# A change to a kernel

A Trainium2 kernel in raw Bass. Each change is traced through the code before it is run; then its result is given, and at the end why.

## The inputs

The reference program's inputs, by name, type and shape:

~~~text
L0_attn_X: float32 [32, 256, 128]
L0_attn_Wq: float32 [128, 64]
L0_attn_Wk: float32 [128, 64]
L0_attn_Wv: float32 [128, 128]
L0_ffn_classifier_weight: float32 [40, 128]
L0_ffn_e_score_correction_bias: float32 [40]
L0_ffn_gate_up_proj: float32 [40, 128, 128]
L0_ffn_down_proj: float32 [32, 128, 64]
L1_attn_xk: float32 [4, 128, 128]
L1_attn_xv: float32 [4, 128, 128]
L1_attn_time_decay: float32 [128, 1]
L1_attn_time_first: float32 [128, 1]
L1_attn_time_mix_k: float32 [1, 1, 128]
L1_attn_time_mix_v: float32 [1, 1, 128]
L1_attn_time_mix_r: float32 [1, 1, 128]
L1_attn_Wk: float32 [128, 128]
L1_attn_Wv: float32 [128, 128]
L1_attn_Wr: float32 [128, 128]
L1_attn_Wo: float32 [128, 128]
L1_ffn_q_w: float32 [128, 128]
L1_ffn_k_w: float32 [128, 128]
L1_ffn_v_w: float32 [128, 128]
L1_ffn_out_w: float32 [128, 128]
L1_ffn_gate_w: float32 [128, 128]
L1_ffn_gate_b: float32 [128]
L1_ffn_scale_w: float32 [16, 8]
L1_ffn_n1_g: float32 [128]
L1_ffn_n1_b: float32 [128]
L1_ffn_n2_g: float32 [128]
L1_ffn_n2_b: float32 [128]
L1_ffn_moe_gate_w: float32 [128, 8]
L1_ffn_moe_gate_b: float32 [8]
L1_ffn_w1: float32 [8, 128, 256]
L1_ffn_b1: float32 [8, 256]
L1_ffn_ln_g: float32 [8, 256]
L1_ffn_ln_b: float32 [8, 256]
L1_ffn_w2: float32 [8, 256, 128]
L1_ffn_b2: float32 [8, 128]
L1_ffn_res_scale: float32 [8]
~~~

## The kernel

This version passes the check below. Parts that the changes do not touch are left out, as marked.

~~~python
from contextlib import ExitStack, contextmanager
import concourse.bass as bass
from concourse import mybir
F32 = mybir.dt.float32
F32R = mybir.dt.float32r
BF16 = mybir.dt.bfloat16
I32 = mybir.dt.int32
U32 = mybir.dt.uint32
ALU = mybir.AluOpType
ACT = mybir.ActivationFunctionType
AX = mybir.AxisListType
P = 128
# ... lines 13 to 18 left out
def after(eng, sem, count):
    if isinstance(count, int) and count <= 0:
        return
    eng.wait_ge(sem, count)
# ... lines 23 to 28 left out
class Chain:
    def __init__(self, eng, sem, per, turn=None):
        self.eng, self.sem, self.per, self.turn = eng, sem, per, turn
# ... lines 32 to 39 left out
    def step_apart(self, ins):
        self.step(ins)
        self.eng.sem_inc(self.turn, 1)
# ... lines 43 to 84 left out
class Core:
    def __init__(self, nc, ctx, tiles):
# ... lines 87 to 89 left out
        self.X = sb("X", [P, tiles, D])
        self.stats = sb("stats", [P, tiles, 6])
        self.mean = sb("mean", [P, tiles, 1])
        self.rstd = sb("rstd", [P, tiles, 1])
        self.ident = sb("ident", [P, P])
        self.identb = sb("identb", [P, P], BF16)
def norm_phase(nc, K, name):
    with ExitStack() as c:
# ... lines 98 to 102 left out
        def _(v):
            ch = Chain(v, s["norm_chain"], MOMENT_STEPS + RSQRT_STEPS)
            ch.begin(0)
            st = [K.stats[:, :, i:i + 1] for i in range(6)]
# ... lines 107 to 109 left out
class FfnWeights:
    def __init__(self, nc, K, c, cls_w, down):
        ET, H = cls_w.shape
        ER, _, I = down.shape
        pairs = ER // 2
        sb = lambda nm, s, dt=F32: c.enter_context(nc.sbuf_tensor(nm, s, dt))
        K.ER, K.ET, K.I, K.pairs = ER, ET, I, pairs
        K.wg = [sb(f"wg{k}", [P, ER, I], F32R) for k in "hl"]
        K.wu = [sb(f"wu{k}", [P, ER, I], F32R) for k in "hl"]
        K.wd = sb("wd", [P, pairs, D])
        K.wc = sb("wc", [P, ET])
        K.bias = sb("cls_bias", [P, ET])
def prologue(nc, K, T, W):
    x_dram = T["L0_attn_X"]
    cls_w, cls_b, gate_up, down = (T[f"L0_ffn_{k}"] for k in ("classifier_weight", "e_score_correction_bias", "gate_up_proj", "down_proj"))
    ER, ET, I, pairs, H = K.ER, K.ET, K.I, K.pairs, D
    E, F = W.E, W.F
    T0 = K.tiles * P
    with ExitStack() as c:
# ... lines 129 to 134 left out
        ps = [c.enter_context(nc.psum_tensor(f"ps_w{i}", [P, 4, P], F32)) for i in range(2)]
# ... lines 136 to 147 left out
        def _(sp):
# ... lines 149 to 154 left out
            for i in range(loads):
                sp.dma_start(K.X[:, i * per:(i + 1) * per, :], xs[:, i * per:(i + 1) * per, :]).then_inc(s[f"x_loaded{i}"], 16)
# ... lines 157 to 165 left out
        def _(pool):
            pool.memset(ones[:], 1.0).then_inc(s["ones_set"], 1)
            pool.wait_ge(s["ones_set"], 1)
            pool.affine_select(out=K.ident[:], in_=ones[:], compare_op=ALU.is_equal, fill=0.0, base=0,
                               pattern=[[-1, P]], channel_multiplier=1).then_inc(s["ident_set"], 1)
            pool.wait_ge(s["ident_set"], 1)
            pool.tensor_copy(K.identb[:], K.ident[:])
# ... lines 173 to 193 left out
        def _(pe):
            pe.wait_ge(s["ident_set"], 1)
            for j in range(jobs):
# ... lines 197 to 206 left out
                for i in range(4):
                    if j < ER // 4:
                        m = pe.transpose(ps[j % 2][:, i, :], raw_gu[:, 4 * j + i, :], K.ident[:])
                    elif j < jobs - 1:
                        p = 4 * (j - ER // 4) + i
                        m = pe.transpose(ps[j % 2][:, i, :], raw_d[:, 2 * p:2 * p + 2, :].rearrange("p e f -> p (e f)"), K.ident[:])
                    elif i == 0:
                        m = pe.transpose(ps[j % 2][:, 0, 0:ET], raw_c[:], K.ident[0:ET, 0:ET])
# ... lines 215 to 222 left out
        def _(act):
            act.dma_start(raw_d[:], down.rearrange("e d f -> d e f")).then_inc(s["d_loaded"], 16)
            act.dma_start(K.bias[:], cls_b.rearrange("(a e) -> a e", a=1).to_broadcast([P, ET])).then_inc(s["b_loaded"], 16)
            for j in range(jobs - 1):
                act.wait_ge(s["turned"], j + 1)
                for to, frm in places(0, j):
                    m = act.copy(to, frm)
                m.then_inc(s["high_ready"], 1)
        @block.vector
        def _(v):
# ... lines 233 to 254 left out
            for i in range(loads):
                v.wait_ge(s[f"x_loaded{i}"], 16)
                for t in range(i * per, (i + 1) * per):
                    v.bn_stats(K.stats[:, t, :], K.X[:, t, :])
def l0_ffn(nc, K, name):
    ER, ET, pairs = K.ER, K.ET, K.pairs
    G = 4
    N = G * P
# ... lines 263 to 268 left out
    with ExitStack() as c:
        sb = lambda nm, s, dt=F32: c.enter_context(nc.sbuf_tensor(f"{nm}_{name}", s, dt))
        ps = lambda nm, s, dt=F32: c.enter_context(nc.psum_tensor(f"{nm}_{name}", s, dt))
# ... lines 272 to 275 left out
        wT = sb("wT", [ER, N])
# ... lines 277 to 284 left out
        gated = [sb(f"gated{i}", [P, N]) for i in range(2)]
# ... lines 286 to 290 left out
        s = c.enter_context(semaphores(nc, name, (
# ... lines 292 to 294 left out
            "outT_ready", "out_turned", "y_ready", "out_read", "route_chain", "out_chain", "turn",
# ... lines 296 to 298 left out
        def _(sp):
            for t in range(-1, n):
# ... lines 301 to 307 left out
                if t + 1 < n:
                    sp.wait_ge(s["wT_ready"], t + 2)
                    sp.dma_start(wrow[(t + 1) % 2], wT[:]).then_inc(s["w_stored"], 16)
# ... lines 311 to 321 left out
        def _(pe):
# ... lines 323 to 326 left out
            def body(t, par, prev, cur, nxt):
                for p in range(pairs):
# ... lines 329 to 345 left out
                    if nxt and p == 1:
                        pe.wait_ge(s["xn_ready"], t + 2)
                        after(pe, s["out_read"], t - 1)
                        for j in range(G):
                            m = pe.transpose(pm[:, j * P:(j + 1) * P], xn[1 - par][:, j, :], K.ident[:])
# ... lines 351 to 357 left out
                    if prev and p == 5:
                        pe.wait_ge(s["outT_ready"], t)
                        after(pe, s["logits_read"], t + 2 if nxt else 0)
                        for j in range(G):
                            m = pe.transpose(pm[:, j * P:(j + 1) * P], outT[:, j * P:(j + 1) * P], K.ident[:])
                        m.then_inc(s["out_turned"], 1)
                    if nxt and p == TURN_W:
                        pe.wait_ge(s["w_ready"], t + 2)
                        after(pe, s["out_read"], t if prev else 0)
                        for j in range(G):
                            m = pe.transpose(pm[0:ER, j * P:(j + 1) * P], w[:, j, 0:ER], K.ident[:])
# ... lines 369 to 375 left out
        def _(act):
            def body(t, par, prev, cur, nxt):
                for p in range(pairs):
                    if prev and p == LAG:
                        act.wait_ge(s["down_done"], t * pairs)
                        after(act, s["out_turned"], t - 1)
                        act.copy(outT[:], po[:]).then_inc(s["outT_ready"], 1)
# ... lines 383 to 387 left out
                    if nxt and p == 2:
                        act.wait_ge(s["xn_turned"], t + 2)
                        act.copy(xTh[1 - par][:], pm[:])
                        act.copy(xT[1 - par][:], pm[:]).then_inc(s["xT_ready"], 1)
# ... lines 392 to 394 left out
                    if nxt and p == TURN_W + 1:
                        act.wait_ge(s["w_turned"], t + 2)
                        after(act, s["w_stored"], 16 * (t + 1))
                        act.copy(wT[:], pm[0:ER, :]).then_inc(s["wT_ready"], 1)
            slots(act, n, body)
        @block.vector
        def _(v):
            route = Chain(v, s["route_chain"], 7, s["turn"])
            out = Chain(v, s["out_chain"], 2, s["turn"])
            v.memset(biased[:], BIG).then_inc(s["pad_set"], 1)
            v.wait_ge(s["pad_set"], 1)
            def gate(t, p):
# ... lines 407 to 409 left out
                v.tensor_tensor(gated[p % 2][:], silu[p % 2][:], pu[p % 2][:], ALU.mult).then_inc(s["gated_done"], 1)
            def weigh(t, p):
# ... lines 412 to 415 left out
                v.tensor_tensor(hid[p % HB][:], gated[p % 2][:], wide[p % WIDE][:], ALU.mult).then_inc(s["hid_done"], 1)
# ... lines 417 to 428 left out
            def write(t):
                out.step_apart(v.scalar_tensor_tensor(K.X[:, bass.ds(t * G, G), :], ysum[:], 0.5 * SCALE,
                                                      K.X[:, bass.ds(t * G, G), :], ALU.mult, ALU.add))
            def new_stats(t):
                for j in range(G):
                    m = v.bn_stats(K.stats[:, t * G + j, :], K.X[:, t * G + j, :])
                out.step(m)
                out.end()
            def norm(t, par):
                for j in range(G):
                    m = v.tensor_scalar(xn[par][:, j, :], K.X[:, t * G + j, :], K.mean[:, t * G + j, :],
                                        K.rstd[:, t * G + j, :], ALU.subtract, ALU.mult)
                m.then_inc(s["xn_ready"], 1)
            def center(t):
# ... lines 443 to 445 left out
                route.step(v.tensor_reduce(rmax[:], pl, AX.X, ALU.max))
                v.tensor_tensor(logit[:], pl, rmax[:, :, None].to_broadcast([P, G, ET]),
                                ALU.subtract).then_inc(s["logits_read"], 1)
            def softmax(t):
                v.wait_ge(s["exp_done"], t + 1)
                route.step(v.tensor_reduce(rsum[:], expd[:], AX.X, ALU.add))
# ... lines 452 to 464 left out
            def zero_weight(t, par):
                v.wait_ge(s["w_ready"], t + 1)
                v.sem_inc(s["turn"], 1)
                v.tensor_reduce(zero_w[par][:], w[:, :, ER:ET], AX.X, ALU.add).then_inc(s["zero_ready"], 1)
# ... lines 469 to 498 left out
def l0_attention(nc, K, wq_d, wk_d, wv_d, seq, name):
    DQ = wq_d.shape[1]
    R = seq // P
# ... lines 502 to 504 left out
    with ExitStack() as c:
        sb = lambda nm, s, dt=F32: c.enter_context(nc.sbuf_tensor(f"{nm}_{name}", s, dt))
        ps = lambda nm, s, dt=F32: c.enter_context(nc.psum_tensor(f"{nm}_{name}", s, dt))
# ... lines 508 to 515 left out
        pS, pT, pO = ps("pS", [P, W]), ps("pT", [P, W]), ps("pO", [P, R, D])
        s = c.enter_context(semaphores(nc, name, (
            "w_loaded", "mask_zero", "mask_set", "wq_scaled", "xn_ready", "xn_turned", "xT_ready", "qk_done", "v_done", "qk_ready",
            "v_ready", "scores_done", "masked", "max_ready", "exp_done", "probs_turned", "probsT_ready",
            "out_done", "inv_ready", "x_written", "turn")))
# ... lines 521 to 535 left out
        def _(pe):
            def body(t, par, prev, cur, nxt, pre):
# ... lines 538 to 543 left out
                if prev:
                    pe.wait_ge(s["exp_done"], t)
                    after(pe, s["probsT_ready"], t - 1)
                    for j in range(W // P):
                        m = pe.transpose(pT[:, j * P:(j + 1) * P], probs[:, j * P:(j + 1) * P], K.ident[:])
                    m.then_inc(s["probs_turned"], 1)
                if pre:
                    pe.wait_ge(s["xn_ready"], t + 3)
                    after(pe, s["xT_ready"], t + 2)
                    for j in range(R):
                        m = pe.transpose(px[:, j * P:(j + 1) * P], xn[:, j, :], K.ident[:])
                    m.then_inc(s["xn_turned"], 1)
                if prev:
                    pe.wait_ge(s["probsT_ready"], t)
                    pe.wait_ge(s["v_ready"], t)
                    after(pe, s["x_written"], t - 1)
                    pe.matmul(pO[:, 0, :], probsT[:, 0:P], val[1 - par][:, 0, :], start=True, stop=True)
                    pe.matmul(pO[:, 1, :], probsT[:, P:2 * P], val[1 - par][:, 0, :], start=True, stop=False)
                    pe.matmul(pO[:, 1, :], probsT[:, 2 * P:W], val[1 - par][:, 1, :], start=False,
                              stop=True).then_inc(s["out_done"], 1)
# ... lines 564 to 577 left out
        def _(act):
            def body(t, par, prev, cur, nxt, pre):
                if prev:
                    act.wait_ge(s["probs_turned"], t)
                    after(act, s["out_done"], t - 1)
                    act.copy(probsT[:], pT[:]).then_inc(s["probsT_ready"], 1)
                if pre:
                    act.wait_ge(s["xn_turned"], t + 3)
                    after(act, s["v_done"], t + 1)
                    act.copy(xT[par][:], px[:]).then_inc(s["xT_ready"], 1)
                if cur:
                    act.wait_ge(s["max_ready"], t + 1)
                    after(act, s["probs_turned"], t)
                    after(act, s["inv_ready"], t - 1)
                    act.activation(probs[:, 0:P], sc[:, 0:P], ACT.Exp, bias=nmax[:, 0:1], accum_out=sums[par][:, 0:1])
                    act.activation(probs[:, P:W], sc[:, P:W], ACT.Exp, bias=nmax[:, 1:2],
                                   accum_out=sums[par][:, 1:2]).then_inc(s["exp_done"], 1)
                if nxt:
                    act.wait_ge(s["qk_done"], t + 2)
                    after(act, s["scores_done"], t + 1)
                    act.copy(qk[:], pqk[:]).then_inc(s["qk_ready"], 1)
            slots(act, n, body, ahead=2)
        @block.vector
        def _(v):
            v.wait_ge(s["w_loaded"], 48)
            v.tensor_scalar(wq[:], wq[:], float(DQ) ** -0.5, None, ALU.mult).then_inc(s["wq_scaled"], 1)
            v.wait_ge(s["mask_set"], 1)
            def body(t, par, prev, cur, nxt, pre):
                if pre:
                    after(v, s["xn_turned"], t + 2)
                    for j in range(R):
                        i = (t + 2) * R + j
                        m = v.tensor_scalar(xn[:, j, :], K.X[:, i, :], K.mean[:, i, :], K.rstd[:, i, :],
                                            ALU.subtract, ALU.mult)
                    m.then_inc(s["xn_ready"], 1)
                if cur:
                    v.wait_ge(s["scores_done"], t + 1)
                    after(v, s["exp_done"], t)
                    v.tensor_tensor(sc[:], pS[:], mask[:], ALU.add).then_inc(s["masked"], 1)
                    v.wait_ge(s["masked"], t + 1)
                    v.tensor_reduce(nmax[:, 0:1], sc[:, 0:P], AX.X, ALU.max, negate=True)
                    v.tensor_reduce(nmax[:, 1:2], sc[:, P:W], AX.X, ALU.max, negate=True).then_inc(s["max_ready"], 1)
                if prev:
                    v.wait_ge(s["exp_done"], t)
                    after(v, s["x_written"], t - 1)
                    v.reciprocal(rinv[:], sums[1 - par][:]).then_inc(s["inv_ready"], 1)
                    v.wait_ge(s["inv_ready"], t)
                    v.wait_ge(s["out_done"], t)
                    for j in range(R):
                        i = (t - 1) * R + j
                        m = v.scalar_tensor_tensor(K.X[:, i, :], pO[:, j, :], rinv[:, j:j + 1], K.X[:, i, :], ALU.mult, ALU.add)
                    m.then_inc(s["x_written"], 1)
                    v.wait_ge(s["x_written"], t)
                    v.sem_inc(s["turn"], 1)
                    for j in range(R):
                        v.bn_stats(K.stats[:, (t - 1) * R + j, :], K.X[:, (t - 1) * R + j, :])
                if nxt:
                    v.wait_ge(s["v_done"], t + 2)
                    after(v, s["out_done"], t)
                    v.tensor_copy(val[1 - par][:], pv[:]).then_inc(s["v_ready"], 1)
            slots(v, n, body, ahead=2)
def rwkv(nc, K, T, seq, name):
    R = seq // P
    n = K.tiles // R
    CLAMP, KEPS = 60.0, 1e-8
    with ExitStack() as c:
        sb = lambda nm, s, dt=F32: c.enter_context(nc.sbuf_tensor(f"{nm}_{name}", s, dt))
        ps = lambda nm, s, dt=F32: c.enter_context(nc.psum_tensor(f"{nm}_{name}", s, dt))
        raw = sb("raw", [P, 4, P])
        wT = sb("wT", [P, 4, P])
        mix, omix = sb("mix", [P, 3]), sb("omix", [P, 3])
        tdec, first, decay = sb("tdec", [P, 1]), sb("first", [P, 1]), sb("decay", [P, 1])
        decays = sb("decays", [P, seq])
        xn = sb("xn", [P, R, D])
        xs = [sb(f"xs{i}", [P, seq + 1]) for i in range(2)]
        wnow, wbefore = sb("wnow", [P, 3, P]), sb("wbefore", [P, 3, P])
        kmin, kv = sb("kmin", [P, seq]), sb("kv", [P, seq])
        kc, th, o = ([sb(f"{k}{i}", [P, seq]) for i in range(2)] for k in ("kc", "th", "o"))
        sk, skv = sb("sk", [P, seq + 1]), sb("skv", [P, seq + 1])
        den, num = sb("den", [P, seq]), sb("num", [P, seq])
        gated = [sb(f"gated{i}", [P, seq]) for i in range(2)]
        inv1, inv2, near = sb("inv1", [P, P]), sb("inv2", [P, P]), sb("near", [P, P])
        denk = [sb(f"denk{i}", [P, seq]) for i in range(2)]
        keps, nmean = sb("keps", [P, 1]), sb("nmean", [P, K.tiles, 1])
        pkv = [ps(f"pkv{i}", [P, 2, seq]) for i in range(2)]
        px, pr, pO, pw = ps("px", [P, seq]), ps("pr", [P, seq]), ps("pO", [P, R, D]), ps("pw", [P, 4, P])
        s = c.enter_context(semaphores(nc, name, (
            "loaded", "w_turned", "w_ready", "setup", "set_chain", "xn_ready", "xn_turned", "xs_ready",
            "w_mixed", "proj_done", "kmin_ready", "kc_ready", "th_ready", "chain", "kv_ready", "o_ready", "out_done",
            "x_written", "turn", "shift_set", "den_ready", "denk_ready", "gated", "inv_chain", "o2_ready")))
        block = c.enter_context(nc.Block())
        @block.sync
        def _(sp):
            for i, w in enumerate(("Wk", "Wv", "Wr", "Wo")):
                sp.dma_start(raw[:, i, :], T[f"L1_attn_{w}"]).then_inc(s["loaded"], 16)
            for i, w in enumerate(("k", "v", "r")):
                sp.dma_start(mix[:, i:i + 1], T[f"L1_attn_time_mix_{w}"].rearrange("a b c -> c (a b)")).then_inc(s["loaded"], 16)
            sp.dma_start(tdec[:], T["L1_attn_time_decay"]).then_inc(s["loaded"], 16)
            sp.dma_start(first[:], T["L1_attn_time_first"]).then_inc(s["loaded"], 16)
        LOADS = 16 * 9
        @block.tensor
        def _(pe):
            pe.wait_ge(s["loaded"], LOADS)
            for i in range(4):
                m = pe.transpose(pw[:, i, :], raw[:, i, :], K.ident[:])
            m.then_inc(s["w_turned"], 1)
            def body(t, par, prev, cur, nxt, pre):
                if nxt:
                    if isinstance(t, int) and t == -1:
                        pe.wait_ge(s["w_mixed"], 1)
                    pe.wait_ge(s["xs_ready"], t + 2)
                    after(pe, s["kv_ready"], t)
                    after(pe, s["th_ready"], t + 1)
                    x = xs[1 - par]
                    for i, to in enumerate((pkv[1 - par][:, 0, :], pkv[1 - par][:, 1, :], pr[:])):
                        pe.matmul(to, wnow[:, i, :], x[:, 1:seq + 1], start=True, stop=False)
                        m = pe.matmul(to, wbefore[:, i, :], x[:, 0:seq], start=False, stop=True)
                    m.then_inc(s["proj_done"], 1)
                if pre:
                    pe.wait_ge(s["xn_ready"], t + 3)
                    after(pe, s["xs_ready"], t + 2)
                    for j in range(R):
                        m = pe.transpose(px[:, j * P:(j + 1) * P], xn[:, j, :], K.ident[:])
                    m.then_inc(s["xn_turned"], 1)
                if prev:
                    pe.wait_ge(s["o_ready"], t)
# ... lines 704 to 710 stand in the diff
        def _(act):
            act.wait_ge(s["loaded"], LOADS)
            act.activation(tdec[:], tdec[:], ACT.Exp).then_inc(s["set_chain"], 1)
            act.wait_ge(s["set_chain"], 1)
            act.activation(decay[:], tdec[:], ACT.Exp, scale=-1.0)
            act.activation(first[:], first[:], ACT.Exp).then_inc(s["setup"], 1)
            act.wait_ge(s["w_turned"], 1)
            act.copy(wT[:, 0:3, :], pw[:, 0:3, :])
            act.activation(wT[:, 3, :], pw[:, 3, :], ACT.Copy, scale=0.5).then_inc(s["w_ready"], 1)
            act.wait_ge(s["shift_set"], 2)
            def body(t, par, prev, cur, nxt, pre):
                if pre:
                    after(act, s["xn_turned"], t + 2)
                    for j in range(R):
                        i = (t + 2) * R + j
                        m = act.activation(xn[:, j, :], K.X[:, i, :], ACT.Identity, bias=nmean[:, i, :], scale=K.rstd[:, i, :])
                    m.then_inc(s["xn_ready"], 1)
                if cur:
                    act.wait_ge(s["den_ready"], t + 1)
                    after(act, s["o_ready"], t - 1)
                    after(act, s["o2_ready"], t - 1)
                    act.activation(denk[par][:], den[:], ACT.Identity, bias=keps[:]).then_inc(s["denk_ready"], 1)
                if nxt:
                    act.wait_ge(s["proj_done"], t + 2)
                    after(act, s["gated"], t)
                    act.activation(th[1 - par][:], pr[:], ACT.Tanh, scale=0.5).then_inc(s["th_ready"], 1)
                    act.wait_ge(s["kmin_ready"], t + 2)
                    act.activation(kc[1 - par][:], kmin[:], ACT.Exp).then_inc(s["kc_ready"], 1)
                if pre:
# ... lines 740 to 745 stand in the diff
            v.memset(keps[:], KEPS).then_inc(s["shift_set"], 1)
            v.scalar_tensor_tensor(nmean[:], K.mean[:], -1.0, K.rstd[:], ALU.mult, ALU.mult).then_inc(s["shift_set"], 1)
            for i in range(2):
                v.memset(xs[i][:, 0:1], 0.0)
            v.memset(sk[:, 0:1], 0.0)
            v.memset(skv[:, 0:1], 0.0)
            v.wait_ge(s["loaded"], LOADS)
            v.tensor_scalar(omix[:], mix[:], -1.0, 1.0, ALU.mult, ALU.add)
            v.wait_ge(s["setup"], 1)
            v.tensor_copy(decays[:], decay[:].to_broadcast([P, seq])).then_inc(s["set_chain"], 1)
            v.wait_ge(s["set_chain"], 2)
            v.wait_ge(s["w_ready"], 1)
            for i in range(3):
                v.tensor_scalar(wnow[:, i, :], wT[:, i, :], mix[:, i:i + 1], None, ALU.mult)
                m = v.tensor_scalar(wbefore[:, i, :], wT[:, i, :], omix[:, i:i + 1], None, ALU.mult)
            m.then_inc(s["w_mixed"], 1)
            ch = Chain(v, s["chain"], 3)
            def body(t, par, prev, cur, nxt, pre):
                if cur:
                    ch.begin(t)
                    after(v, s["o_ready"], t)
                    v.wait_ge(s["kc_ready"], t + 1)
                    v.tensor_tensor_scan(sk[:, 1:seq + 1], decays[:], kc[par][:], 0.0, ALU.mult, ALU.add)
                    v.tensor_tensor(kv[:], kc[par][:], pkv[par][:, 1, :], ALU.mult).then_inc(s["kv_ready"], 1)
                    v.wait_ge(s["kv_ready"], t + 1)
                    after(v, s["denk_ready"], t)
                    v.scalar_tensor_tensor(den[:], kc[par][:], first[:], sk[:, 0:seq], ALU.mult, ALU.add).then_inc(s["den_ready"], 1)
                    ch.step(v.tensor_tensor_scan(skv[:, 1:seq + 1], decays[:], kv[:], 0.0, ALU.mult, ALU.add))
                if nxt:
                    v.wait_ge(s["proj_done"], t + 2)
                    after(v, s["kc_ready"], t + 1)
                    v.tensor_scalar(kmin[:], pkv[1 - par][:, 0, :], CLAMP, None, ALU.min).then_inc(s["kmin_ready"], 1)
                if cur:
                    ch.step(v.scalar_tensor_tensor(num[:], kv[:], first[:], skv[:, 0:seq], ALU.mult, ALU.add))
                    v.wait_ge(s["th_ready"], t + 1)
                    after(v, s["o2_ready"], t - 1)
                    v.scalar_tensor_tensor(gated[par][:], th[par][:], 1.0, num[:], ALU.add, ALU.mult).then_inc(s["gated"], 1)
                    v.wait_ge(s["denk_ready"], t + 1)
                    ch.step(v.reciprocal(inv1[:], denk[par][:, 0:P]))
                    v.wait_ge(s["gated"], t + 1)
                    after(v, s["out_done"], t - 1)
# ... lines 787 to 797 stand in the diff
        @block.gpsimd
        def _(pool):
            ch = Chain(pool, s["inv_chain"], 10)
            half = slice(P, 2 * P)
            def body(t, par):
                pool.wait_ge(s["denk_ready"], t + 1)
                after(pool, s["o2_ready"], t)
                d = denk[par][:, half]
                ch.begin(t)
                ch.step(pool.tensor_scalar(inv2[:].bitcast(I32), d.bitcast(I32), -1.0, RECIPROCAL_SEED, ALU.mult, ALU.add))
                for _ in range(3):
                    ch.step(pool.tensor_tensor(near[:], d, inv2[:], ALU.mult))
                    ch.step(pool.tensor_scalar(near[:], near[:], -1.0, 2.0, ALU.mult, ALU.add))
                    ch.step(pool.tensor_tensor(inv2[:], near[:], inv2[:], ALU.mult))
                pool.wait_ge(s["gated"], t + 1)
                after(pool, s["out_done"], t - 1)
                pool.tensor_tensor(o[par][:, half], gated[par][:, half], inv2[:], ALU.mult).then_inc(s["o2_ready"], 1)
                ch.end()
            for t in range(n):
                body(t, t % 2)
HEADS_A_GROUP = 4
ROWS = P // HEADS_A_GROUP
def l1_ffn(nc, K, T, W, seq, name, out=None):
    with ExitStack() as c:
        Y = c.enter_context(nc.sbuf_tensor(f"Y_{name}", [P, K.tiles, TOKEN_ROW], F32))
        l1_attention(nc, K, Y, T, seq, name + "a")
        norm_phase(nc, K, name + "n")
        l1_experts(nc, K, Y, T, W, name + "e", out)
def l1_attention(nc, K, Y, T, seq, name):
    H, HD = T["L1_ffn_scale_w"].shape
    R = seq // P
    assert R == 2 and H * HD == D and 3 * HD < ROWS
    n = K.tiles // R
    HG = HEADS_A_GROUP
    NG = H // HG
    HH = H // 2
    USED = 3 * HD
    LAST = P - 1
    WEIGH_SLOTS = (6, 11, 14)
    PB = 8
    SM = float(HD) ** -0.5
    QC, KC, ZC, VC = 0, D, 2 * D, 2 * D + H
    WIDTH = 3 * D + H
    BAND_DMAS, ROW_DMAS = 16 * HG, 16
    with ExitStack() as c:
        sb = lambda nm, s, dt=F32: c.enter_context(nc.sbuf_tensor(f"{nm}_{name}", s, dt))
        ps = lambda nm, s, dt=F32: c.enter_context(nc.psum_tensor(f"{nm}_{name}", s, dt))
        wall = sb("wall", [P, WIDTH])
        wo, wgate, gb = sb("wo", [P, D]), sb("wgate", [P, D]), sb("gb", [P, 1])
        sw, swq = sb("sw", [P, H, HD]), sb("swq", [P, H, HD])
        xn, xT, th, qs = sb("xn", [P, R, D]), sb("xT", [P, seq]), sb("th", [P, R, H]), sb("qs", [P, R, H, HD])
        qrow, krow = sb("qrow", [P, R, H, ROWS]), sb("krow", [P, R, H, ROWS])
        qT = [sb(f"qT{i}", [P, NG // 2, seq], F32R) for i in range(2)]
        qD = [sb(f"qD{i}", [P, NG, HG, seq], F32R) for i in range(2)]
        kT = [sb(f"kT{i}", [P, NG, seq], F32R) for i in range(2)]
        vnew = sb("vnew", [P, R, D])
        va = [sb(f"va{i}", [P, R, H, ROWS]) for i in range(2)]
        nmax = sb("nmax", [P, R, H])
        mrow = [sb(f"mrow{i}", [HH, seq], F32R) for i in range(2)]
        probs = [sb(f"probs{i}", [P, 2, seq]) for i in range(PB)]
        av = [sb(f"av{i}", [P, NG // 2, seq]) for i in range(2)]
        rden, on, onT = sb("rden", [P, R, HH]), sb("on", [P, R, D]), sb("onT", [P, seq])
        tg, og = sb("tg", [P, seq]), sb("og", [P, seq])
        p1 = [ps(f"p1{i}", [P, R, seq]) for i in range(2)]
        p2 = [ps(f"p2{i}", [P, 2, seq]) for i in range(2)]
        pav = ps("pav", [P, NG // 2, seq])
        pA = ps("pA", [P, R, 2 * seq])
        pC = ps("pC", [P, 2 * seq])
        s = c.enter_context(semaphores(nc, name, (
            "loaded", "set_chain", "w_set", "rows_zeroed", "y_formed", "va_ready", "pturn", "xn_ready", "xn_turned", "xT_ready", "proj_done", "v_ready",
            "qs_ready", "qhi_ready", "qlo_ready", "klo_ready", "kq_turned", "kT_ready", "qT_ready", "qD_loaded0", "qD_loaded1",
            "smax_done", "nmax_done", "nmax_turned", "mrow_ready", "max_loaded0", "max_loaded1",
            "scores_done", "exp_done", "av_done", "av_ready", "av_turned", "rden_ready", "on_ready", "on_turned",
            "onT_ready", "gate_done", "tg_ready", "og_ready", "attn_done", "y_written", "turn")))
        block = c.enter_context(nc.Block())
        LOADS = 16 * 7
        @block.sync
        def _(sp):
            sp.dma_start(wall[:, QC:QC + D], T["L1_ffn_q_w"]).then_inc(s["loaded"], 16)
            sp.dma_start(wall[:, KC:KC + D], T["L1_ffn_k_w"]).then_inc(s["loaded"], 16)
            sp.dma_start(wall[:, VC:VC + D], T["L1_ffn_v_w"]).then_inc(s["loaded"], 16)
            sp.dma_start(wo[:], T["L1_ffn_out_w"]).then_inc(s["loaded"], 16)
# ... lines 880 to 896 left out
        def _(pool):
# ... lines 898 to 904 left out
            def max_rows(t, par, half):
                pool.wait_ge(s["mrow_ready"], 2 * t + half + 1)
                pool.sem_inc(s["pturn"], 1)
# ... lines 908 to 910 left out
            def body(t, par, prev, cur, nxt, pre):
                if nxt:
                    pool.wait_ge(s["v_ready"], t + 2)
                    after(pool, s["av_done"], H * t)
                    pool.sem_inc(s["pturn"], 1)
                    pool.tensor_copy(va[1 - par][:, :, :, 0:HD],
                                     vnew[:].rearrange("p r (h d) -> p r h d", h=H)).then_inc(s["va_ready"], 1)
                if pre:
                    pool.wait_ge(s["xn_ready"], t + 3)
                    pool.sem_inc(s["pturn"], 1)
                    pool.tensor_copy(Y[:, bass.ds((t + 2) * R, R), 0:D], xn[:]).then_inc(s["y_formed"], 1)
# ... lines 922 to 927 left out
        def _(pe):
# ... lines 929 to 947 left out
            def turn_rows(half):
                for r in range(R):
                    for g in range(2):
                        f = slice((2 * half + g) * HG, (2 * half + g + 1) * HG)
                        o = slice(g * seq + r * P, g * seq + (r + 1) * P)
                        pe.transpose(pA[:, 0, o], krow[:, r, f, :], K.ident[:])
                        m = pe.transpose(pA[:, 1, o], qrow[:, r, f, :], K.ident[:])
                m.then_inc(s["kq_turned"], 1)
            def turn_max(t, half):
                pe.wait_ge(s["nmax_done"], H * t + HH * (half + 1))
                for r in range(R):
                    m = pe.transpose(pC[0:HH, r * P:(r + 1) * P], nmax[:, r, HH * half:HH * (half + 1)], K.ident[:])
# ... lines 960 to 974 left out
            def turn_av(t, half):
                pe.wait_ge(s["av_ready"], 2 * t + half + 1)
                for r in range(R):
                    for g in range(2):
                        o = (r * 2 + g) * P
                        m = pe.transpose(pC[:, o:o + P], av[half][:, g, r * P:(r + 1) * P], K.ident[:])
                m.then_inc(s["av_turned"], 1)
            def body(t, par, prev, cur, nxt, pre):
                for b in range(H):
# ... lines 984 to 998 left out
                    if b == 2 and pre:
# ... lines 1000 to 1002 left out
                        for r in range(R):
                            m = pe.transpose(pA[:, 0, r * P:(r + 1) * P], xn[:, r, :], K.ident[:])
# ... lines 1005 to 1018 left out
                    if b == 6 and prev:
                        pe.wait_ge(s["on_ready"], 2 * t)
                        for r in range(R):
                            m = pe.transpose(pC[:, r * P:(r + 1) * P], on[:, r, :], K.ident[:])
# ... lines 1023 to 1060 left out
        def _(act):
# ... lines 1062 to 1067 left out
            def body(t, par, prev, cur, nxt, pre):
                for b in range(H):
# ... lines 1070 to 1074 left out
                    if b == 0 and nxt:
                        act.wait_ge(s["kq_turned"], 2 * (t + 1) + 2)
                        act.copy(kT[1 - par][:, NG // 2:NG, :], pA[:, 0, :]).then_inc(s["kT_ready"], 1)
                    if b == 2 and cur:
                        act.wait_ge(s["nmax_turned"], 2 * t + 2)
                        after(act, s["max_loaded1"], ROW_DMAS * t)
                        act.copy(mrow[1][:], pC[0:HH, 0:seq]).then_inc(s["mrow_ready"], 1)
                    if b == 2 and pre:
                        act.wait_ge(s["xn_turned"], t + 3)
                        after(act, s["proj_done"], t + 2)
                        act.copy(xT[:], pA[:, 0, 0:seq]).then_inc(s["xT_ready"], 1)
                    if b == 3 and prev:
                        act.wait_ge(s["av_done"], H * t)
                        after(act, s["av_turned"], 2 * (t - 1))
                        act.copy(av[1][:], pav[:]).then_inc(s["av_ready"], 1)
                    if b == 4 and pre:
# ... lines 1091 to 1094 left out
                        for r in range(R):
                            act.copy(krow[:, r, :, 0:2 * HD].rearrange("p h (k d) -> p h k d", k=2).bitcast(F32R),
                                     pA[:, r, KC:KC + D].rearrange("p (h a d) -> p h a d", h=H, a=1).to_broadcast([P, H, 2, HD]))
                        after(act, s["va_ready"], t + 2)
                        act.copy(vnew[:], pA[:, :, VC:VC + D]).then_inc(s["v_ready"], 1)
                    if b == 6 and prev:
                        act.wait_ge(s["on_turned"], t)
                        after(act, s["og_ready"], t - 1)
                        act.copy(onT[:], pC[:, 0:seq]).then_inc(s["onT_ready"], 1)
                    if b == 6 and pre:
                        act.wait_ge(s["qs_ready"], t + 3)
                        act.copy(twice(qrow, 2), qs[:].rearrange("p r (h a) d -> p (r h) a d", a=1).to_broadcast([P, R * H, 2, HD])).then_inc(s["qhi_ready"], 1)
# ... lines 1107 to 1109 left out
                    if b == 9 and pre:
                        act.wait_ge(s["kq_turned"], 2 * (t + 2) + 1)
                        act.copy(kT[par][:, 0:NG // 2, :], pA[:, 0, :]).then_inc(s["kT_ready"], 1)
                    if b == 11 and nxt:
                        act.wait_ge(s["nmax_turned"], 2 * (t + 1) + 1)
                        after(act, s["max_loaded0"], ROW_DMAS * (t + 1))
                        act.copy(mrow[0][:], pC[0:HH, 0:seq]).then_inc(s["mrow_ready"], 1)
                    if b == 12 and cur:
                        act.wait_ge(s["av_done"], H * t + HH)
                        after(act, s["av_turned"], 2 * t - 1 if prev else 0)
                        act.copy(av[0][:], pav[:]).then_inc(s["av_ready"], 1)
            slots(act, n, body, ahead=2)
        @block.vector
        def _(v):
# ... lines 1124 to 1131 left out
            v.tensor_reduce(wall[:, ZC:ZC + H], swq[:], AX.X, ALU.add).then_inc(s["w_set"], 1)
# ... lines 1133 to 1136 left out
            def maxima(t, h):
# ... lines 1138 to 1140 left out
                v.tensor_reduce(nmax[:, :, h], p1[h % 2][:], AX.X, ALU.max, negate=True).then_inc(s["nmax_done"], 1)
# ... lines 1142 to 1156 left out
            def body(t, par, prev, cur, nxt, pre):
                for b in range(H):
                    if nxt:
                        maxima(t + 1, b)
                    if b == 0 and pre:
                        after(v, s["xn_turned"], t + 2)
                        after(v, s["y_formed"], t + 2)
                        for r in range(R):
                            m = v.tensor_scalar(xn[:, r, :], K.X[:, (t + 2) * R + r, :], K.mean[:, (t + 2) * R + r, :],
# ... lines 1166 to 1188 left out
                    if b == 12 and prev:
                        v.wait_ge(s["attn_done"], t)
                        v.wait_ge(s["y_formed"], t)
                        v.tensor_tensor(Y[:, bass.ds((t - 1) * R, R), 0:D], pA[:, 1, 0:seq].rearrange("p (r d) -> p r d", r=R),
                                        Y[:, bass.ds((t - 1) * R, R), 0:D], ALU.add).then_inc(s["y_written"], 1)
                    if b == 14 and prev:
                        v.wait_ge(s["y_written"], t)
                        v.sem_inc(s["turn"], 1)
                        for r in range(R):
                            v.bn_stats(K.stats[:, (t - 1) * R + r, :], Y[:, (t - 1) * R + r, 0:D])
# ... lines 1199 to 1215 left out
        self.earlier, self.ones = sb("earlier", [P, P], BF16), sb("ones", [P, P], BF16)
# ... lines 1217 to 1223 left out
def l1_experts(nc, K, Y, T, W, name, out=None):
# ... lines 1225 to 1236 left out
    with ExitStack() as c:
        sb = lambda nm, s, dt=F32: c.enter_context(nc.sbuf_tensor(f"{nm}_{name}", s, dt))
        ps = lambda nm, s, dt=F32: c.enter_context(nc.psum_tensor(f"{nm}_{name}", s, dt))
# ... lines 1240 to 1253 left out
        owner, before, row = (sb(k, [P, W.blocks]) for k in ("owner", "before", "row"))
        owner_i, row_i = sb("owner_i", [P, W.blocks], I32), sb("row_i", [P, W.blocks], I32)
        own_hot = sb("own_hot", [E, W.blocks])
        par = sb("par", [P, 5, W.blocks])
# ... lines 1258 to 1271 left out
        py = ps("py", [P, Q, D])
        phx = [p[:].rearrange("p q f -> p (q f)") for p in ph]
        s = c.enter_context(semaphores(nc, name, (
# ... lines 1275 to 1279 left out
            "yg_loaded0", "yg_loaded1", "yg_loaded2", "weight_chain", "z_chain", "padded", "py_read", "yn_ready", "yp_ready", "x_written", "x_shifted", "stored", "all_issued")))
# ... lines 1281 to 1285 left out
        def _(pool):
# ... lines 1287 to 1291 left out
            for u in range(n1):
                pool.wait_ge(s["pos_ready"], u + 1)
                for i in range(STARTS[u], STARTS[u] + SIZES[u]):
                    pool.indirect_dma_start(W.sorted, bass.IndirectOffsetOnAxis(pos[:, i:i + 1].bitcast(U32), 0),
                                            Y[:, i, :], None).then_inc(s["scattered"], 16)
            pool.sem_inc(s["all_issued"], 1)
            for k in range(n2):
                pool.wait_ge(s["y_ready"], k + 1)
                for q in range(Q):
                    pool.indirect_dma_start(W.result, bass.IndirectOffsetOnAxis(xb[k % XB][:, q, D:D + 1].bitcast(U32), 0),
                                            yb[k % YB][:, q, :], None).then_inc(s[f"y_out{k % YB}"], 16)
        @block.sync
        def _(sp):
# ... lines 1305 to 1308 left out
            for e in range(E):
                at = sp.value_load(pad_idx[0:1, e:e + 1], min_val=0, max_val=E * W.region + E * P - P)
                sp.dma_start(W.sorted[bass.ds(at, P), :], W.pad_row[:, e, :]).then_inc(s["padded"], 16)
# ... lines 1312 to 1317 left out
            for k in range(n2):
                if k >= XB:
                    sp.wait_ge(s[f"y_out{(k - XB) % YB}"], 16 * Q * ((k - XB) // YB + 1))
                for q in range(Q):
                    at = first_row(k, q) if k else begun[q]
                    sp.dma_start(xb[k % XB][:, q, :], W.sorted[bass.ds(at, P), :]).then_inc(s[f"xb_loaded{k % XB}"], 16)
# ... lines 1324 to 1329 left out
            if out is not None:
                rows = out.rearrange("b (t p) d -> p (b t) d", p=P)
                for u in range(n3):
                    tok = slice(u * G3, (u + 1) * G3)
                    sp.wait_ge(s["x_written"], u + 1)
                    sp.dma_start(rows[:, tok, :], K.X[:, tok, :]).then_inc(s["stored"], 16)
                sp.wait_ge(s["stored"], 16 * n3)
        @block.tensor
        def _(pe):
            def turn(u):
                pe.wait_ge(s["x1_ready"], u + 1)
                after(pe, s["x1T_ready"], u - 1)
                for j in range(SIZES[u]):
                    m = pe.transpose(phx[u % 2][:, j * P:(j + 1) * P], Y[:, STARTS[u] + j, 0:D], K.ident[:])
# ... lines 1344 to 1362 left out
            turn(0)
            for u in range(n1):
                logits(u)
                if u + 1 < n1:
                    turn(u + 1)
# ... lines 1368 to 1381 left out
            def turn_in(k):
                pe.wait_ge(s[f"xb_loaded{k % XB}"], 16 * Q * (k // XB + 1))
                after(pe, s["xT_ready"], k)
                for q in range(Q):
                    m = pe.transpose(px[:, q * P:(q + 1) * P], xb[k % XB][:, q, 0:D], K.ident[:])
                m.then_inc(s["x_turned"], 1)
            def first(k):
# ... lines 1389 to 1391 left out
                for q in range(Q):
                    e = experts[k][q]
                    pe.matmul(ph[k % 2][:, q, :], W.ones3[:], W.b3[:, bass.ds(e, 1), 0:F].rearrange("k a f -> k (a f)"),
                              start=True, stop=False)
                    m = pe.matmul(ph[k % 2][:, q, :], xT[k % 2][:, q * P:(q + 1) * P],
                                  w1[:, bass.ds(e, 1), :].rearrange("p a f -> p (a f)"), start=False, stop=True)
                    if q % 2:
                        m.then_inc(s["h_done"], 1)
            def turn_hidden(k):
                pe.wait_ge(s["hn_ready"], k + 1)
                after(pe, s["gl_ready"], k)
                for q in range(Q):
                    for f in range(FC):
                        m = pe.transpose(pT[:, f, q * P:(q + 1) * P], hn[k % 2][:, q, f * P:(f + 1) * P], K.ident[:])
                m.then_inc(s["h_turned"], 1)
            def second(k):
                pe.wait_ge(s["gl_ready"], k + 1)
                after(pe, s["py_read"], k)
                for q in range(Q):
                    e = experts[k][q]
                    pe.matmul(py[:, q, :], W.ones3[:], W.b3[:, bass.ds(e, 1), F:F + D].rearrange("k a f -> k (a f)"),
                              start=True, stop=False)
                    for f in range(FC):
                        m = pe.matmul(py[:, q, :], gl[k % 2][:, f, q * P:(q + 1) * P],
                                      w2[:, f, bass.ds(e, 1), :].rearrange("p a f -> p (a f)"), start=False, stop=(f == FC - 1))
# ... lines 1417 to 1430 left out
        def _(act):
# ... lines 1432 to 1437 left out
            def turned(u):
                act.wait_ge(s["x1_turned"], u + 1)
                after(act, s["logits_done"], u - 1)
                act.copy(x1T[u % 2][:, 0:SIZES[u] * P], phx[u % 2][:, 0:SIZES[u] * P]).then_inc(s["x1T_ready"], 1)
# ... lines 1442 to 1454 left out
            act.copy(par[:], pT[:, 0, 0:5 * W.blocks].rearrange("p (i b) -> p i b", i=5)).then_inc(s["par_ready"], 1)
            act.wait_ge(s["par_ready"], 1)
            act.activation(first_gelu[:], par[:, 4, 0:1], ACT.Gelu)
            for k in range(-1, n2 + 1):
                if k + 1 < n2:
                    act.wait_ge(s["x_turned"], k + 2)
                    after(act, s["h_done"], k * Q // 2)
                    act.copy(xT[(k + 1) % 2][:], px[:]).then_inc(s["xT_ready"], 1)
# ... lines 1463 to 1478 left out
            for u in range(n3):
                act.wait_ge(s[f"yg_loaded{u % YG}"], 16 * (u // YG + 1))
                after(act, s["x_written"], u - 1)
# ... lines 1482 to 1486 left out
        def _(v):
# ... lines 1488 to 1501 left out
            def route(u):
# ... lines 1503 to 1517 left out
                rch.step(v.tensor_reduce(chosen[:, tok], index[:, 0:g, :], AX.X, ALU.max))
# ... lines 1519 to 1521 left out
                rch.step(v.tensor_reduce(hsum[:], hot[u % 2][:, 0:g, :].rearrange("p g e -> p e g"), AX.X, ALU.add))
# ... lines 1523 to 1536 left out
            def place(u):
# ... lines 1538 to 1542 left out
                pch.step(v.tensor_reduce(rank[:, 0:g], ranked[:, 0:g, :], AX.X, ALU.add))
# ... lines 1544 to 1559 left out
            ch.step(v.tensor_reduce(need[:], over[:], AX.X, ALU.add))
# ... lines 1561 to 1563 left out
            ch.step(v.tensor_reduce(owner[:], past[:], AX.X, ALU.add))
            ch.step(v.tensor_tensor(past_n[:], past[:], need[:, None, :].to_broadcast([P, W.blocks, E]), ALU.mult))
            ch.step(v.tensor_reduce(before[:], past_n[:], AX.X, ALU.add))
# ... lines 1567 to 1573 left out
            for u in range(n3):
                tok = slice(u * G3, (u + 1) * G3)
                v.tensor_tensor(K.X[:, tok, :], K.X[:, tok, :], W.n2b[:, None, :].to_broadcast([P, G3, D]),
# ... lines 1577 to 1580 left out
            for k in range(n2 + 3):
                hch.begin(k)
                j = k - 3
                if j >= 0:
# ... lines 1585 to 1597 left out
                    for q in range(Q):
                        m = v.bn_stats(st[:, Q + q, :], yb[j % YB][:, q, 0:D])
                if k < n2:
                    for q in range(Q):
                        if q % 2 == 0:
                            v.wait_ge(s["h_done"], (k * Q + q) // 2 + 1)
                        m = v.bn_stats(st[:, q, :], ph[k % 2][:, q, :])
# ... lines 1605 to 1610 left out
                if j >= 0:
# ... lines 1612 to 1615 left out
                    v.sem_inc(s["y_ready"], 1)
# ... lines 1617 to 1621 left out
            def add(u):
                tok = slice(u * G3, (u + 1) * G3)
                v.wait_ge(s["yp_ready"], u + 1)
                v.tensor_tensor(K.X[:, tok, :], K.X[:, tok, :], yn[u % 2][:], ALU.add).then_inc(s["x_written"], 1)
            def new_stats(u):
                v.wait_ge(s["x_written"], u + 1)
                for j in range(G3):
                    v.bn_stats(K.stats[:, u * G3 + j, :], K.X[:, u * G3 + j, :])
# ... lines 1630 to 1638 left out
    B, S, _ = x.shape
    with ExitStack() as ctx:
        K = Core(nc, ctx, B * S // P)
# ... lines 1642 to 1682 left out
~~~

## The check

Each version is built for the chip and then run in the instruction-level simulator with its race detector on. The run must end, and the outputs must be finite and agree with the reference within bounds. A version can fail by a data race, a semaphore race, a deadlock, NaN or inf, wrong values, a read of memory that it has not written, or a refusal by the build. The simulator fills memory that was never written with NaN and refuses most reads of bytes that still belong to an earlier tile.

## Change 1, to the kernel above

~~~diff
--- before.py
+++ after.py
@@ -704,7 +704,8 @@
                     pe.wait_ge(s["o2_ready"], t)
                     after(pe, s["x_written"], t - 1)
                     for j in range(R):
-                        m = pe.matmul(pO[:, j, :], o[1 - par][:, j * P:(j + 1) * P], wT[:, 3, :], start=True, stop=True)
+                        pe.matmul(pO[:, j, :], K.ident[:], K.X[:, (t - 1) * R + j, :], start=True, stop=False)
+                        m = pe.matmul(pO[:, j, :], o[1 - par][:, j * P:(j + 1) * P], wT[:, 3, :], start=False, stop=True)
                     m.then_inc(s["out_done"], 1)
             slots(pe, n, body, ahead=2)
         @block.scalar
@@ -740,6 +741,9 @@
                     act.wait_ge(s["xn_turned"], t + 3)
                     after(act, s["proj_done"], t + 1)
                     act.copy(xs[par][:, 1:seq + 1], px[:]).then_inc(s["xs_ready"], 1)
+                if prev:
+                    act.wait_ge(s["out_done"], t)
+                    act.copy(K.X[:, bass.ds((t - 1) * R, R), :], pO[:]).then_inc(s["x_written"], 1)
             slots(act, n, body, ahead=2)
         @block.vector
         def _(v):
@@ -787,11 +791,7 @@
                     v.tensor_tensor(o[par][:, 0:P], gated[par][:, 0:P], inv1[:], ALU.mult).then_inc(s["o_ready"], 1)
                     ch.end()
                 if prev:
-                    v.wait_ge(s["out_done"], t)
-                    v.tensor_tensor(K.X[:, bass.ds((t - 1) * R, R), :], pO[:], K.X[:, bass.ds((t - 1) * R, R), :],
-                                    ALU.add).then_inc(s["x_written"], 1)
                     v.wait_ge(s["x_written"], t)
-                    v.sem_inc(s["turn"], 1)
                     for j in range(R):
                         v.bn_stats(K.stats[:, (t - 1) * R + j, :], K.X[:, (t - 1) * R + j, :])
             slots(v, n, body, ahead=2)
~~~

### Trace

1. The hunks, in order.
 - PE, `prev`: each j gains `pe.matmul(pO[:, j, :], K.ident[:], K.X[:, (t - 1) * R + j, :], start=True, stop=False)`, and the `o` by `wT[:, 3, :]` product becomes `start=False, stop=True`.
 - ACT, new last block of the body: wait `out_done` at t, copy `pO` into block t-1 of `K.X`, increment `x_written`.
 - DVE, `prev`: the `out_done` wait, the add with its `x_written` increment, and `sem_inc(s["turn"], 1)` go. The `x_written` wait and `bn_stats` stay.

2. Operands. `K.ident` is [128,128] F32 and `K.X[:, i, :]` is [128,D] F32. A matmul computes lhsT.T @ rhs, so the identity gives X itself with token rows on partitions. The second product uses `o[...]` [128 channels, 128 tokens] and `wT[:, 3, :]`, giving [tokens, D] as before. Both members of a group are F32, and 128 output columns fit one bank. The ACT copy maps [P,R,D] to [P,R,D], reading PSUM and writing SBUF, both legal for ScalarE. Arithmetic: X + 0.5·(…), the sum the removed add formed.

3. Accumulation bits. With R=2, `pO` takes 2·128·4 = 1024 bytes. Does the `start=True` of j=1 spoil j=0? The Trainium skill's PSUM page says the first matmul clears bits over the whole bank, not data. The order is start j0, add j0, start j1, add j1: group j0 is finished before the clear, and j1's add meets bits its own first matmul has set. No other matmul stands between a start and its add.

4. Index and first bytes. At t=1, PE reads X rows 0 and 1; at t=5, rows 8 and 9; at t=n, rows 2n-2 and 2n-1, the last. `K.X` was filled in earlier phases, as this phase's ACT normalization reads it at its start without a semaphore for X. `K.ident` already serves the transposes here. A runtime `t` would be a dynamic moving operand, which `W.b3[:, bass.ds(e, 1), ...]` also gives PE; the body of `slots` is left out.

5. Can ACT overwrite X while PE still reads it? `m.then_inc(s["out_done"], 1)` is on the last matmul, and matmuls complete in program order; ACT waits for count t. The earlier ACT reader of block t-1, the `xn` activation at body t-3, was followed by transposes and ACT's wait on `xn_turned`. DVE reads only after `x_written` reaches t. These accesses are ordered.

6. Can PE overwrite `pO` under ACT's copy? PE at t waits `after(pe, s["x_written"], t - 1)`. At t=1 no wait is needed; at t=2 it needs 1, ACT's copy in body 1; at t=n it needs n-1. The wait precedes the added matmul as well.

7. Waits lost with the removed block. DVE's `out_done` at t is implied by `x_written` at t, since ACT waited for it. `o[par]` keeps `after(v, s["out_done"], t - 1)`. `x_written` has one incrementer, ACT, in steps of one. Nothing printed in this phase waits on `turn`, and the `Chain` here gets no turn argument. The writer of X is no longer DVE, so `bn_stats` is gated across engines.

8. Does ACT's new blocking wait close a cycle? At ACT body t it needs PE `prev` t. That needs `o_ready` t and `o2_ready` t, from tile t-1, with `denk_ready` and `gated` at t. ACT issued that denk in body t-1, and DVE and Pool complete the outputs from there. PE's earlier work in body t needs `xs_ready` t+2 and `th_ready` t+1 (ACT body t-1) and `xn_ready` t+3 (start of ACT body t). None lies beyond ACT's wait. DVE body t `cur` needs `denk_ready` t+1, `kc_ready` t+1, `th_ready` t+1, all before ACT's end; its `x_written` t comes after its own `kmin_ready`, `den_ready` and `o_ready`. At t=1: ACT passes with out_done 1, from o_ready 1 and o2_ready 1 in body 0. At t=n only `prev` runs and the chain PE, ACT, DVE drains.

9. Bank sharing. The reader of `pO` changes from DVE to ACT. `pO`, `px`, `pr` and `pw` are separate `nc.psum_tensor` allocations, though their bank numbers are not printed; the removed DVE read could already overlap PE's later `px` transposes, so separation is already needed there.

10. Forecast: no fault survives. The riskiest access is ACT's write of `K.X` beside PE's read of the same block, closed by `act.wait_ge(s["out_done"], t)`. A residual doubt rests on the left-out `slots`. A pass is expected.

Verdict before the run: it passes the check (chance of passing: 85 in 100).

### Result

The version passed the check.

## Why change 1 passed

A near version failed with a data race:

~~~text
PsumBankConflict: PSUM bank conflict (core 0): DVE READ(pO_r1) and the earlier Activation READ(pO_r1) both use PSUM bank 4, partitions 0-31, and nothing orders them: the earlier instruction is Activation instruction #2222 and engine DVE is only synchronized with Activation instructions through #2218.
Prior Instruction I-20424 : ACT TensorCopy wait:S[out_done_r1]>=1 out=[dt.float32@X_set:[[8192, 128], [1, 256]]] in=[dt.float32@pO_r1_set:[[256, 128], [1, 256]]]  update:S[x_written_r1]++1
Current Instruction I-20668 : DVE BNStats wait:S[out_done_r1]>=1 out=[dt.float32@stats_set:[[384, 128], [1, 6]]] in=[dt.float32@pO_r1_set:[[256, 128], [1, 128]]] 
~~~

From that version to this one:

~~~diff
--- before.py
+++ after.py
@@ -665,5 +665,5 @@
             "loaded", "w_turned", "w_ready", "setup", "set_chain", "xn_ready", "xn_turned", "xs_ready",
             "w_mixed", "proj_done", "kmin_ready", "kc_ready", "th_ready", "chain", "kv_ready", "o_ready", "out_done",
-            "x_written", "turn", "shift_set", "den_ready", "denk_ready", "gated", "inv_chain", "o2_ready", "stats_taken")))
+            "x_written", "turn", "shift_set", "den_ready", "denk_ready", "gated", "inv_chain", "o2_ready")))
         block = c.enter_context(nc.Block())
         @block.sync
@@ -704,5 +704,4 @@
                     pe.wait_ge(s["o2_ready"], t)
                     after(pe, s["x_written"], t - 1)
-                    after(pe, s["stats_taken"], t - 1)
                     for j in range(R):
                         pe.matmul(pO[:, j, :], K.ident[:], K.X[:, (t - 1) * R + j, :], start=True, stop=False)
@@ -793,8 +792,7 @@
                     ch.end()
                 if prev:
-                    v.wait_ge(s["out_done"], t)
+                    v.wait_ge(s["x_written"], t)
                     for j in range(R):
-                        m = v.bn_stats(K.stats[:, (t - 1) * R + j, :], pO[:, j, :])
-                    m.then_inc(s["stats_taken"], 1)
+                        v.bn_stats(K.stats[:, (t - 1) * R + j, :], K.X[:, (t - 1) * R + j, :])
             slots(v, n, body, ahead=2)
         @block.gpsimd
~~~

The change moves the evacuation of `pO` from DVE to ACT, and `bn_stats` still needs the new values. It could most easily have broken at that reader. Here DVE runs `v.wait_ge(s["x_written"], t)` and reads `K.X[:, (t - 1) * R + j, :]` from SBUF, so ACT's copy is the only printed reader of `pO`, and PE's next write waits through `after(pe, s["x_written"], t - 1)`.

The near version waited on `out_done` and ran `bn_stats` on `pO[:, j, :]`. Its message shows ACT's copy and DVE's BNStats both holding `wait:S[out_done_r1]>=1`, both reading bank 4, partitions 0-31, with DVE synchronized with ACT only through #2218 while the copy is #2222. PE was held back by `stats_taken`, but nothing ordered the two readers.

The rule comes from the message and from the Trainium skill's PSUM page: two engines on one bank and quadrant collide, reads against reads included. The wait on `x_written` also orders ACT's write of X before DVE's read.

The accumulation holds too: each group opens with `start=True` and closes before the next opens, so the clearing of the bank's bits costs nothing.

The trace in hindsight. The forecast was right. Steps 5 to 7 decided it: DVE's only new-value read is gated by `x_written`, and PE's reuse of `pO` waits on the same semaphore. Recounted, the numbers hold: 2·128·4 = 1024 bytes, rows 8 and 9 at t=5, a need of 1 at t=2 and n-1 at t=n.

Step 9 weighed `pO` against `px`, `pr` and `pw` and did not spell out the pair ACT and DVE on `pO` itself, though step 7's `x_written` gate covers it. Steps 4 and 8 and the residual doubt rest on the left-out `slots`; step 9 rests on `px`, `pr`, `pO` and `pw` being separate allocations. The pass settles, for the simulator, the deadlock doubt and the dynamic operand doubt; for the chip it settles nothing (not run).

To carry over. When a PSUM evacuation moves to another engine, check that every other engine's access to that bank, reads included, is ordered with the new reader, and not merely that each waits for the matmul.
